# A change to a kernel

A Trainium2 kernel in Tile. Each change is traced through the code before it is run; then its result is given, and at the end why.

## The inputs

The reference program's inputs, by name, type and shape:

~~~text
x: float32 [8, 512, 256]
ctx_1024: float32 [8, 64, 256]
mask_BxSxS2_ik1: int32 [8, 512, 64]
L0_attn_W_q: float32 [256, 256]
L0_attn_W_k: float32 [256, 256]
L0_attn_W_v: float32 [256, 256]
L0_attn_W_o: float32 [256, 256]
L0_attn_W_down_kv: float32 [256, 64]
L0_attn_W_up_k: float32 [64, 256]
L0_attn_W_up_v: float32 [64, 256]
L0_ffn_W_exp: float32 [256, 1024]
L0_ffn_b_exp: float32 [1024]
L0_ffn_up_weights: float32 [10, 512, 2, 2]
L0_ffn_up_bias: float32 [1024]
L0_ffn_down_weights: float32 [10, 512, 2, 2]
L0_ffn_W_con: float32 [1024, 256]
L0_ffn_b_con: float32 [256]
L0_ffn_down_bias: float32 [256]
L1_attn_wq: float32 [1024, 256]
L1_attn_w_kv_down: float32 [128, 256]
L1_attn_w_k_up: float32 [1024, 128]
L1_attn_w_v_up: float32 [1024, 128]
L1_attn_wo: float32 [256, 1024]
L1_xattn_Wq1: float32 [256, 512]
L1_xattn_Wk1: float32 [256, 512]
L1_xattn_Wv1: float32 [256, 512]
L1_xattn_Wk2: float32 [256, 512]
L1_xattn_Wv2: float32 [256, 512]
L1_xattn_Wo: float32 [512, 256]
L1_xattn_bo: float32 [256]
L1_ffn_gamma: float32 [256]
L1_ffn_beta: float32 [256]
L1_ffn_router_w: float32 [8, 256]
L1_ffn_W1: float32 [8, 256, 1024]
L1_ffn_W2: float32 [8, 1024, 256]
~~~

## The kernel

This version passes the check below. Parts that the changes do not touch are left out, as marked.

~~~python
from contextlib import ExitStack, contextmanager
from functools import partial
import numpy as np
import concourse.bass as bass
import concourse.tile as tile
from concourse import mybir
from concourse._compat import with_exitstack
from concourse.masks import make_identity
F32 = mybir.dt.float32
I32 = mybir.dt.int32
AF = mybir.ActivationFunctionType
ALU = mybir.AluOpType
AX = mybir.AxisListType
PSUM = bass.MemoryType.PSUM
P = 128
S = 512
D = 256
S2 = 64
NT = S // P
KC = D // P
NEG = -1.0e30
LN_EPS = 1e-5
SLOT = 2048
BLK = 256
def _pipeline(units, stages, later=None):
    units = list(units)
    for step in range(len(units) + len(stages) - 1):
        for k, stage in enumerate(stages):
            if 0 <= step - k < len(units):
                stage(*units[step - k])
        if later:
            later.pop(0)()
    while later:
        later.pop(0)()
@with_exitstack
def decoder_kernel(ctx: ExitStack, tc: tile.TileContext, a: dict, out: bass.AP):
    nc = tc.nc
    NB = a["x"].shape[0]
    NE = a["mo_w1"].shape[0]
    REGION = NB * S
    NBLK = 2 * REGION // BLK + NE - 1
    pe, act, dve, pool, sp = nc.tensor, nc.scalar, nc.vector, nc.gpsimd, nc.sync
    const = ctx.enter_context(tc.tile_pool(name="const", bufs=1))
    ring = ctx.enter_context(tc.tile_pool(name="ring", bufs=8))
    work = ctx.enter_context(tc.tile_pool(name="work", bufs=2))
    pp = {}
    @contextmanager
    def psum(name, s, t, o):
        with (
            tc.tile_pool(name=f"ps_s{name}", bufs=s, space=PSUM) as pp["s"],
            tc.tile_pool(name=f"ps_t{name}", bufs=t, space=PSUM) as pp["t"],
            tc.tile_pool(name=f"ps_o{name}", bufs=o, space=PSUM) as pp["o"],
        ):
            yield
    def phase(name):
        return tc.tile_pool(name=name, bufs=2, side="right", reuse_waits="tile")
    def slot(name):
        return ring.tile([P, SLOT], F32, tag="slot", name=name)
    def s_tile(name):
        return pp["s"].tile([P, 2, 512], F32, tag="s", name=name)
    def t_tile(name):
        return pp["t"].tile([P, 4, P], F32, tag="t", name=name)
    def o_tile(name):
        return pp["o"].tile([P, 512], F32, tag="o", name=name)
    n_evac = [0]
    def evac(dst, src):
        n_evac[0] += 1
        if n_evac[0] % 2:
            dve.tensor_copy(dst, src)
        else:
            act.copy(dst, src)
    ident = const.tile([P, P], F32, name="ident")
    make_identity(nc, ident)
    mhalf = const.tile([P, NT], F32, name="mhalf")
    pool.memset(mhalf, -0.5)
    one = const.tile([1, 1], F32, name="one")
    pool.memset(one, 1.0)
    row16 = const.tile([P, 4], F32, name="row16")
    pool.memset(row16, 0.0)
    pool.affine_select(
        out=row16, in_=row16, compare_op=ALU.not_equal, fill=1.0, base=-16, pattern=[[-32, 4]], channel_multiplier=1
    )
    aug = const.tile([P, 1], F32, name="aug")
    dve.tensor_reduce(aug, row16, AX.X, ALU.add)
    noaug = const.tile([P, 1], F32, name="noaug")
    dve.tensor_scalar(noaug, aug, -1.0, 1.0, ALU.mult, ALU.add)
    xs = [const.tile([P, NT, D], F32, name=f"x{b}") for b in range(NB)]
    def load_x(b):
        sp.dma_start(out=xs[b], in_=a["x"][b].rearrange("(i p) d -> p i d", p=P))
    load_x(0)
    def rows(w):
        return w.rearrange("(c p) n -> p c n", p=P)
# ... lines 93 to 102 left out
    wo0 = const.tile([P, KC, D], F32, name="wo0")
    decay = slot("decay").rearrange("p (i n) -> p i n", i=NT)
    sp.dma_start(out=wkT, in_=rows(a["l0_wkT"]))
    sp.dma_start(out=wvT, in_=rows(a["l0_wvT"]))
    sp.dma_start(out=wdown, in_=rows(a["l0_wdown"]))
    sp.dma_start(out=wq0, in_=rows(a["l0_wq"]))
    sp.dma_start(out=wupk, in_=a["l0_wupk"])
    sp.dma_start(out=wupv, in_=a["l0_wupv"])
    sp.dma_start(out=fall, in_=a["decay"][0].partition_broadcast(P))
    sp.dma_start(out=rise, in_=a["decay"][S - 1].partition_broadcast(P))
    dve.tensor_scalar(rise, rise, float(np.exp(0.01 * (S - 1))), None, ALU.mult)
    for t in (fall, rise):
        dve.tensor_scalar(t, t, noaug, aug, ALU.mult, ALU.add)
    sp.dma_start(out=decay, in_=a["decay"].rearrange("(i p) n -> p i n", p=P))
    sp.dma_start(out=wo0, in_=rows(a["l0_wo"]))
    for b in range(1, NB):
        load_x(b)
    wup = slot("wup").rearrange("p (c n) -> p c n", c=KC)
    wdnT = slot("wdnT").rearrange("p (c n) -> p c n", c=KC)
    sp.dma_start(out=wup, in_=rows(a["ff_wexp"]))
    sp.dma_start(out=wdnT, in_=rows(a["ff_wconT"]))
    upb = const.tile([P, 8], F32, name="upb")
    sp.dma_start(out=upb, in_=a["ff_upb"].rearrange("(c p) -> p c", p=P))
    dnb = const.tile([P, D], F32, name="dnb")
    dnb2 = work.tile([P, D], F32, tag="r", name="dnb2", bufs=1)
    sp.dma_start(out=dnb, in_=a["ff_bcon"].partition_broadcast(P))
    sp.dma_start(out=dnb2, in_=a["ff_dbias"].partition_broadcast(P))
    pool.tensor_tensor(dnb, dnb, dnb2, ALU.add)
    bo1 = const.tile([P, D], F32, name="bo1")
    sp.dma_start(out=bo1, in_=a["xa_bo"].partition_broadcast(P))
    ctxT = const.tile([P, KC, NB * S2], F32, name="ctxT")
    sp.dma_start(out=ctxT, in_=rows(a["ctxT"]))
    small = const.tile([P, 16], F32, name="small")
    sp.dma_start(out=small, in_=a["small"])
    hmask, rev = small[:, 0:8], small[:, 8:16]
    def transposed(dst, src, width=D):
        for c in range(width // P):
            t = t_tile("tT")
            for i in range(NT):
                pe.transpose(t[:, i, :], src[:, i, c * P : (c + 1) * P], ident)
            evac(dst[:, c, :], t.rearrange("p i n -> p (i n)"))
    def x_transposed(b):
        xT = work.tile([P, KC, S], F32, tag="xT", name="xT")
        transposed(xT, xs[b])
        return xT
    def normed(dst, r):
        st = work.tile([P, NT, 6], F32, tag="st", name="st")
        mv = work.tile([P, NT, 2], F32, tag="mv", name="mv")
        ve = work.tile([P, NT], F32, tag="ve", name="ve")
        rs = work.tile([P, NT], F32, tag="rs", name="rs")
        for i in range(NT):
            dve.bn_stats(st[:, i, :], r[:, i, :])
            dve.bn_aggr(mv[:, i, :], st[:, i, :])
        dve.tensor_scalar(ve, mv[:, :, 1], LN_EPS, None, ALU.add)
        pool.tensor_tensor(rs, ve, mhalf, ALU.pow)
        for i in range(NT):
            dve.tensor_scalar(
                dst[:, i, :], r[:, i, :], mv[:, i, 0:1], rs[:, i : i + 1], ALU.subtract, ALU.mult
            )
    def r_tile():
        return work.tile([P, NT, D], F32, tag="r", name="r", bufs=1)
    def project_and_norm(b, lhs, w, n, plus, later=None):
        r = r_tile()
        def piece(i2):
# ... lines 167 to 178 left out
            if i2 == NT // 2 - 1:
                normed(xs[b], r)
        for i2 in range(NT // 2):
            if later is None:
                piece(i2)
            else:
                later.append(partial(piece, i2))
    def p_tile(n=S, bufs=3):
        return ph.tile([P, 2, n], F32, tag="p", name="p", bufs=bufs)
    def pt_tile():
        return ph.tile([P, 2, NT, P], F32, tag="pt", name="pt")
    def col(name, n):
        return work.tile([P, n], F32, tag=name, name=name, bufs=4)
    def masked_softmax(s, p, m, n, scale, add_or_mult, sums, at):
        mx = col("mx", 2)
        nm = col("nm", 2)
# ... lines 195 to 212 left out
    def probs_transposed(p, pt, n):
        for j in range(2):
            t = t_tile("tP")
            for k in range(n):
                pe.transpose(t[:, k, :], p[:, j, k * P : (k + 1) * P], ident)
            evac(pt[:, j, 0:n, :], t[:, 0:n, :])
    def butterfly_ops(bfly, bias_row, ahead=4):
        def coef(name, k, at, rows_):
            w = bfly.tile([P, 512], F32, tag="coef", name="coef", bufs=ahead + 1)
            sp.dma_start(out=w[0:rows_], in_=a[name][k, at].partition_broadcast(rows_))
            return w
        def stage(name, k, ys, cross):
# ... lines 225 to 227 left out
            for y, rows_, n in ys:
                v = y.rearrange("p c (k two s) -> p c k two s", two=2, s=stride)
                va, vb = v[:, :, :, 0, :], v[:, :, :, 1, :]
                def temp(name):
                    t = bfly.tile([P, KC * 512], F32, tag=name, name=name, bufs=1)
                    return t[0:rows_, 0 : n * 512].rearrange("p (c k s) -> p c k s", c=n, s=stride)
                def scaled_by(dst, src, w, rows_=rows_, n=n):
                    w = w[0:rows_].rearrange("p (k s) -> p k s", s=stride).unsqueeze(1)
                    pool.tensor_tensor(dst, src, w.to_broadcast([rows_, n, nb, stride]), ALU.mult)
# ... lines 237 to 243 left out
        def stages():
            row = bias_row.unsqueeze(1)
            for k in range(10):
                yield from stage("ff_upw", k, ((wup, P, KC), (row, 1, 1)), (1, 2))
            for k in reversed(range(10)):
                yield from stage("ff_dnw", k, ((wdnT, P, KC),), (2, 1))
        waiting = []
        for fetch, run in stages():
            waiting.append((fetch and fetch(), run))
            if sum(w is not None for w, _ in waiting) == ahead:
                while True:
                    w, run = waiting.pop(0)
                    run(*([] if w is None else [w]))
                    yield
# ... lines 258 to 262 left out
    live = {}
    def qk_tiles():
        q = ph.tile([P, S], F32, tag="q", name="q")
        k = ph.tile([P, S], F32, tag="k", name="k")
        return q, k
    def l0_prepare(b):
        def turn(c):
            if c == 0:
                live["xT", b] = work.tile([P, KC, S], F32, tag="xT", name="xT")
            t = t_tile("tT")
            for i in range(NT):
                pe.transpose(t[:, i, :], xs[b][:, i, c * P : (c + 1) * P], ident)
            act.copy(live["xT", b][:, c, :], t.rearrange("p i n -> p (i n)"))
        def latent():
            xT = live["xT", b]
            latT = work.tile([P, S], F32, tag="lat", name="lat")
            o = t_tile("o_lat").rearrange("p i n -> p (i n)")
            for k in range(KC):
                pe.matmul(o[0:64, :], lhsT=wlat[:, k, :], rhs=xT[:, k, :], start=(k == 0), stop=(k == KC - 1))
            act.copy(latT[0:64, :], o[0:64, :])
            live["lat", b] = latT
        def values():
# ... lines 285 to 299 left out
            live["att", b] = work.tile([P, NT, D], F32, tag="att", name="att")
        return [partial(turn, 0), partial(turn, 1), latent, values]
    def l0_project(b, g):
        xT, latT = live["xT", b], live["lat", b]
        q, k = qk_tiles()
        s = s_tile("s_qk")
        for c in range(KC):
            pe.matmul(s[:, 0, :], lhsT=wq0[:, c, g * P : (g + 1) * P], rhs=xT[:, c, :], start=(c == 0), stop=(c == KC - 1))
        pe.matmul(s[:, 1, :], lhsT=wupk[:, g * P : (g + 1) * P], rhs=latT[0:64, :], start=True, stop=True)
        act.copy(q, s[:, 0, :])
        act.activation(k, s[:, 1, :], AF.Identity, bias=aug)
        live["qk", b, g] = q, k
        live["mx", b, g] = col("mx", 16).rearrange("p (i j) -> p i j", i=NT)
        live["diag", b, g] = diags[g % 2]
# ... lines 314 to 341 left out
    def l0_shift(b, g):
# ... lines 343 to 350 left out
        for name, x, tab in (("kr", k, rise), ("kf", k, fall), ("qf", q, fall), ("qr", q, rise)):
            t = ph.tile([P, S], F32, tag=name, name=name)
# ... lines 353 to 355 left out
    def l0_probs(b, g, kt):
# ... lines 357 to 370 left out
        for s in s2:
            pt = ph.tile([P, 2, S], F32, tag="pt", name="pt", bufs=3)
# ... lines 373 to 375 left out
    def l0_values(b, g, kt):
# ... lines 377 to 389 left out
        if kt == NT - 1:
            oT = ph.tile([P, S], F32, tag="oT", name="oT", bufs=1)
# ... lines 392 to 395 left out
        oT, att = live.pop(("oT", b, g)), live["att", b]
# ... lines 397 to 408 left out
    def l0_output(b):
        aT = ph.tile([P, KC, S], F32, tag="aT", name="aT", bufs=1)
        r = r_tile()
        def turn(c):
            t = t_tile("tT")
            for i in range(NT):
                pe.transpose(t[:, i, :], live["att", b][:, i, c * P : (c + 1) * P], ident)
            act.copy(aT[:, c, :], t.rearrange("p i n -> p (i n)"))
        def product(i2):
            o = t_tile("o_out").rearrange("p (j i) n -> p j (i n)", j=2)
            for j in range(2):
                i = 2 * i2 + j
                for c in range(KC):
                    pe.matmul(
                        o[:, j, :], lhsT=aT[:, c, i * P : (i + 1) * P], rhs=wo0[:, c, :], start=(c == 0), stop=(c == KC - 1)
                    )
            dve.tensor_tensor(r[:, 2 * i2 : 2 * i2 + 2, :], o, xs[b][:, 2 * i2 : 2 * i2 + 2, :], ALU.add)
            if i2 == 1:
                normed(xs[b], r)
        return [partial(turn, 0), partial(turn, 1), partial(product, 0), partial(product, 1)]
    with tc.tile_pool(name="bfly", bufs=1, side="right") as bfly, phase("l0_self") as ph, psum("a", 3, 1, 1):
        vaug = [ph.tile([P, NT, 288], F32, name=f"vaug{n}", bufs=1) for n in range(2)]
        mneg = ph.tile([P, NT, P], F32, name="mneg", bufs=1)
# ... lines 432 to 448 left out
        bias_row = bfly.tile([1, 1024], F32, name="bias_row")
        sp.dma_start(out=bias_row, in_=a["ff_bexp"].rearrange("(o n) -> o n", o=1))
# ... lines 451 to 490 left out
        l0_finish(*units[-1])
        later.extend(l0_output(NB - 1))
        for piece in later:
            piece()
# ... lines 495 to 499 left out
        dve.tensor_tensor(upb, o[:, 0:8], upb, ALU.add)
    ctx.enter_context(psum("b", 2, 2, 2))
    wqT = slot("wqT").rearrange("p (c n) -> p c n", c=KC)
    wqTp = slot("wqTp").rearrange("p (c n) -> p c n", c=KC)
# ... lines 504 to 512 left out
    sp.dma_start(out=wqT, in_=rows(a["at_wqT"]))
    sp.dma_start(out=wkdT, in_=rows(a["at_wkdT"]))
    sp.dma_start(out=wkuT, in_=a["at_wkuT"])
    sp.dma_start(out=wvuT, in_=a["at_wvuT"])
    sp.dma_start(out=cs, in_=a["rope"].rearrange("t p n -> p t n"))
    sp.dma_start(out=causal, in_=a["causal"])
    sp.dma_start(out=woT1, in_=rows(a["at_woT"]))
    def l0x_pre(b, i):
# ... lines 521 to 523 left out
        bd = work.tile([P, KC, 8, S2], F32, tag="att", name="bd")
        for c in range(KC):
            pool.tensor_tensor(
                bd[:, c],
                ctxT[:, c, b * S2 : (b + 1) * S2].unsqueeze(1).to_broadcast([P, 8, S2]),
                hmask.unsqueeze(2).to_broadcast([P, 8, S2]),
                ALU.mult,
            )
        mi = ph.tile([P, NT, S2], I32, tag="mi", name="mi")
        sp.dma_start(out=mi, in_=a["mask"][b].rearrange("(i p) k -> p i k", p=P))
        bias = ph.tile([P, NT, S2], F32, tag="bias", name="bias")
        dve.tensor_scalar(bias, mi, 1.0, 1.0e9, ALU.subtract, ALU.mult)
        v2 = ph.tile([P, 8, 32], F32, tag="v2", name="v2")
        pool.memset(v2, 0.0)
        for j in range(2):
            sp.dma_start(
                out=v2[64 * j : 64 * (j + 1), :, 16 * j : 16 * (j + 1)],
                in_=a["ctx"][b * S2 : (b + 1) * S2, :].rearrange("k (h two n) -> k h two n", two=2, n=16)[:, :, j, :],
            )
        live["xT", b], live["bd", b], live["bias", b], live["v2", b] = xT, bd, bias, v2
    def l0x_scores(b, i):
# ... lines 545 to 556 left out
        dve.scalar_tensor_tensor(
            p,
            s.rearrange("p c (h k) -> p (c h) k", k=S2),
            0.25,
            bias[:, i, :].unsqueeze(1).to_broadcast([P, 16, S2]),
            ALU.mult,
            ALU.add,
        )
        dve.tensor_reduce(mx, p, AX.X, ALU.max)
        dve.tensor_tensor(p, p, mx.unsqueeze(2).to_broadcast([P, 16, S2]), ALU.subtract)
        act.activation(p, p, AF.Exp)
        dve.tensor_reduce(sums, p, AX.X, ALU.add)
        live["p", b, i] = p, sums
    def l0x_transposes(b, i):
        p, sums = live.pop(("p", b, i))
        pf = p.rearrange("p h k -> p (h k)")
        pt = pt_tile().rearrange("p j k n -> p (j k) n")
        for c in range(2):
            t = t_tile("tP")
            for h in range(4):
                pe.transpose(t[:, h, :], pf[:, (4 * c + h) * P : (4 * c + h + 1) * P], ident)
            evac(pt[:, 4 * c : 4 * c + 4, :], t)
        live["pt", b, i] = pt, sums
    def l0x_values(b, i):
        pt, sums = live.pop(("pt", b, i))
        v2 = live["v2", b]
        o = o_tile("o_xpv")
# ... lines 584 to 590 left out
        dve.tensor_tensor(
            r[:, i, :].rearrange("p (h n) -> p h n", h=16),
            o[:, 0:D].rearrange("p (h n) -> p h n", h=16),
            rsum.unsqueeze(2).to_broadcast([P, 16, 16]),
            ALU.mult,
        )
        pool.tensor_tensor(r[:, i, :], r[:, i, :], xs[b][:, i, :], ALU.add)
        if i == NT - 1:
            normed(xs[b], r)
    with phase("l0_context") as ph:
        _pipeline(
            [(b, i) for b in range(NB) for i in range(NT)], [l0x_pre, l0x_scores, l0x_transposes, l0x_values]
        )
    def half_swapped(dst, src):
        d = dst.rearrange("p (h two n) -> p h two n", two=2, n=32)
        s = src.rearrange("p (h two n) -> p h two n", two=2, n=32)
        for j in range(2):
            pool.tensor_copy(d[:, :, j, :], s[:, :, 1 - j, :])
    for c in range(KC):
        half_swapped(wqTp[:, c, :], wqT[:, c, :])
    half_swapped(wkuTp, wkuT)
    def big_tile(name, bufs=1):
        return ph.tile([P, 8, S], F32, tag="big", name=name, bufs=bufs)
    def ffn_up(b):
# ... lines 615 to 631 left out
        xb = work.tile([P, NT, D], F32, tag="att", name="xb")
        pool.tensor_tensor(xb, xs[b], dnb.unsqueeze(1).to_broadcast([P, NT, D]), ALU.add)
        live["g", b] = g, xb
    def ffn_down(b):
        g, xb = live.pop(("g", b))
        project_and_norm(b, g, wdn, 8, xb)
    with phase("l0_ffn") as ph:
        wdn = ph.tile([P, 8, D], F32, tag="wdn", name="wdn", bufs=1)
        for f in range(0, 8, 2):
# ... lines 641 to 643 left out
            evac(wdn[:, f : f + 2, :].rearrange("p f n -> p (f n)"), t.rearrange("p j n -> p (j n)"))
        _pipeline([(b,) for b in range(NB)], [ffn_up, ffn_down])
    dram = ctx.enter_context(tc.tile_pool(name="dram", bufs=1, space=bass.MemoryType.DRAM))
    rows_in = dram.tile([NE * REGION, D], F32, name="rows_in")
    rows_out = dram.tile([NBLK * BLK, D], F32, name="rows_out")
    zero = work.tile([P, NT, D], F32, tag="att", name="zero")
    pool.memset(zero, 0.0)
    fills = rows_in.rearrange("(n r p) d -> n p r d", p=P, r=2 * NT)
    for n in range(NE * REGION // (2 * NT * P)):
        for j in range(2):
            sp.dma_start(out=fills[n, :, j * NT : (j + 1) * NT, :], in_=zero)
    def roped(dst, s):
        ab = ph.tile([P, 2, S], F32, tag="rope", name="rope")
        dve.tensor_tensor(ab, s, cs, ALU.mult)
        pool.tensor_tensor(dst, ab[:, 0, :], ab[:, 1, :], ALU.add)
    def l1_pre(b, c, i):
        if i:
            return
        if c == 0:
            xT = x_transposed(b)
            latT = work.tile([P, S], F32, tag="lat", name="lat")
# ... lines 665 to 669 left out
        xT, latT = live["xT", b], live["lat", b]
        cols = slice(c * P, (c + 1) * P)
        q, k = qk_tiles()
        s = s_tile("s_q")
# ... lines 674 to 684 left out
        v = ph.tile([P, NT, P], F32, tag="vc", name="vc")
        act.copy(v, t)
        live["qkv", b, c] = q, k, v
    def scaled(p, sums, n):
        rsum = col("rsum", 4)
        dve.reciprocal(rsum[:, 0:2], sums[:, 0:2])
        for j in range(2):
            dve.tensor_scalar(p[:, j, 0:n], p[:, j, 0:n], rsum[:, j : j + 1], None, ALU.mult)
    put_off = []
    def nothing(*_):
        pass
    def l1_scores(b, c, i):
# ... lines 697 to 705 left out
        sums = col("sums", 4)
        masked_softmax(s, p, causal[:, S - n : S], n, 1.0 / 8.0, (ALU.add, ALU.max), sums, 0)
        scaled(p, sums, n)
        live["p", b, c, i] = p
    def l1_transposes(b, c, i):
        pt = pt_tile()
        probs_transposed(live.pop(("p", b, c, i)), pt, i + 1)
        live["pt", b, c, i] = pt
    def out_tile(b, c, i):
        if i == 0:
            live["o", b, c] = o_tile("o_pv")
        return live["o", b, c][:, i * P : (i + 1) * P]
    def out_done(b, c, w, n, plus, then=None):
        if c == 0:
            live["aT", b] = big_tile("aT")
        aT = live["aT", b]
        evac(aT[:, c, :], live.pop(("o", b, c)))
        if c == n - 1:
            project_and_norm(b, aT, w, n, plus(), put_off)
            if then:
                then(b)
    def l1_values(b, c, i):
        pt = live.pop(("pt", b, c, i))
        _, _, v = live["qkv", b, c]
        o = out_tile(b, c, i)
# ... lines 731 to 739 left out
        if i == NT - 1:
            out_done(b, c, woT1, 8, lambda: xs[b])
    with phase("l1_self") as ph:
        _pipeline(
            [(b, c, i) for b in range(NB) for c in range(8) for i in range(NT)],
            [l1_pre, l1_scores, nothing, l1_transposes, l1_values],
            put_off,
# ... lines 747 to 756 left out
    for dst, name in ((wk2, "xa_wk2"), (wv2, "xa_wv2"), (wq1, "xa_wq1"), (wk1, "xa_wk1"), (wv1, "xa_wv1"), (wo1, "xa_wo")):
        sp.dma_start(out=dst, in_=rows(a[name]))
    NC2 = NB * S2
    k2 = slot("k2").rearrange("p (c n) -> p c n", c=4)
    for c in range(4):
# ... lines 762 to 771 left out
    def l1x_pre(b, c, i):
        if i:
            return
        if c == 0:
# ... lines 776 to 781 left out
            vx = work.tile([P, S], F32, tag="lat", name="vx")
            evac(vx[0:S2, :], o[0:S2, :])
            live["xT", b], live["vx", b] = xT, vx
        xT = live["xT", b]
        cols = slice(c * P, (c + 1) * P)
        q, k = qk_tiles()
        s = s_tile("s_qk")
# ... lines 789 to 803 left out
        v = ph.tile([P, NT, P], F32, tag="vc", name="vc")
        act.copy(v, t)
        live["qkv", b, c] = q, k, v
    def l1x_scores(b, c, i):
# ... lines 808 to 811 left out
        for j in range(2):
# ... lines 813 to 816 left out
            pe.matmul(s[:, S : S + S2], lhsT=lhsT, rhs=k2[h : h + 64, c, b * S2 : (b + 1) * S2], start=True, stop=True)
            dve.tensor_reduce(nm[:, j : j + 1], s[:, 0 : S + S2], AX.X, ALU.max, negate=True)
            act.activation(
                p[:, j, :], s[:, 0 : S + S2], AF.Exp, bias=nm[:, j : j + 1], accum_out=sums[:, j : j + 1]
# ... lines 821 to 823 left out
    def l1x_transposes(b, c, i):
        p = live.pop(("p", b, c, i))
        pt = pt_tile()
        probs_transposed(p, pt, NT)
        t = t_tile("tP2")
        for j in range(2):
            pe.transpose(t[0:S2, j, :], p[:, j, S : S + S2], ident)
        pt2 = ph.tile([P, 2, P], F32, tag="pt2", name="pt2")
        evac(pt2[0:S2], t[0:S2, 0:2, :])
        live["pt", b, c, i] = pt, pt2
    def l1x_values(b, c, i):
        pt, pt2 = live.pop(("pt", b, c, i))
        _, _, v = live["qkv", b, c]
        vx = live["vx", b]
# ... lines 838 to 850 left out
        def plus():
            xb = work.tile([P, NT, D], F32, tag="att", name="xb")
            pool.tensor_tensor(xb, xs[b], bo1.unsqueeze(1).to_broadcast([P, NT, D]), ALU.add)
            return xb
        if i == NT - 1:
            out_done(b, c, wo1, 4, plus, routed)
    keep = ctx.enter_context(tc.tile_pool(name="routing", bufs=1))
    gb = keep.tile([P, 2, KC], F32, name="gb")
    sp.dma_start(out=gb[:, 0, :], in_=a["mo_gamma"].rearrange("(c p) -> p c", p=P))
    sp.dma_start(out=gb[:, 1, :], in_=a["mo_beta"].rearrange("(c p) -> p c", p=P))
    rw = keep.tile([P, KC, NE], F32, name="rw")
    sp.dma_start(out=rw, in_=rows(a["mo_rwT"]))
    ones = keep.tile([P, P], F32, name="ones")
    under = keep.tile([P, P], F32, name="under")
    pool.memset(ones, 1.0)
    pool.affine_select(
        out=under, in_=ones, compare_op=ALU.is_gt, fill=0.0, base=0, pattern=[[1, P]], channel_multiplier=-1
    )
    inumbers = keep.tile([P, NBLK], I32, name="inumbers")
    numbers = keep.tile([P, NBLK], F32, name="numbers")
    steps = keep.tile([P, NBLK], F32, name="steps")
    region = keep.tile([P, NE], F32, name="region")
    count = keep.tile([P, NE], F32, name="count")
    pool.iota(inumbers, pattern=[[1, NBLK]], base=0, channel_multiplier=0)
    dve.tensor_copy(numbers, inumbers)
    dve.tensor_scalar(steps, numbers, float(BLK), None, ALU.mult)
    dve.tensor_scalar(region, numbers[:, 0:NE], float(REGION), None, ALU.mult)
    pool.memset(count, 0.0)
    picks = keep.tile([P, 2, NB * NT, NE], F32, name="picks")
    ranks = keep.tile([P, 2, NB * NT], F32, name="ranks")
    shares = keep.tile([P, 2, NB * NT], F32, name="shares")
    def e_tile(name):
        return work.tile([P, NT, NE], F32, tag=name, name=name, bufs=1)
    def e_col(name):
        return work.tile([P, NT], F32, tag=name, name=name, bufs=1)
    def over_e(c):
        return c.unsqueeze(2).to_broadcast([P, NT, NE])
    def over_i(c):
        return c.unsqueeze(1).to_broadcast([P, NT, NE])
    def route_norm(b):
        z = work.tile([P, NT, D], F32, tag="att", name="z")
        normed(z, xs[b])
        dve.tensor_scalar(xs[b], xs[b], 2.0, None, ALU.mult)
        live["z", b] = z
    def route_transposes(b):
        z = live["z", b]
        xnT = work.tile([P, KC, S], F32, tag="xT", name="xnT")
        for c in range(KC):
            t = t_tile("tZ")
            for i in range(NT):
                pe.transpose(t[:, i, :], z[:, i, c * P : (c + 1) * P], ident)
            act.activation(
                xnT[:, c, :],
                t.rearrange("p i n -> p (i n)"),
                AF.Identity,
                bias=gb[:, 1, c : c + 1],
                scale=gb[:, 0, c : c + 1],
            )
        live["xnT", b] = xnT
    def route_picks(b):
        xnT = live.pop(("xnT", b))
        o = o_tile("o_r")[:, 0 : NT * NE].rearrange("p (i e) -> p i e", e=NE)
        for i in range(NT):
            for c in range(KC):
# ... lines 915 to 920 left out
                )
        pr, top, hit, rest = e_tile("pr"), e_col("top"), e_tile("hit"), e_tile("rest")
        dve.tensor_reduce(top, o, AX.X, ALU.max)
        dve.tensor_tensor(pr, o, over_e(top), ALU.subtract)
        act.activation(pr, pr, AF.Exp, scale=1.0 / 1.5)
        dve.tensor_reduce(top, pr, AX.X, ALU.add)
        dve.reciprocal(top, top)
        dve.tensor_tensor(pr, pr, over_e(top), ALU.mult)
        tokens = slice(b * NT, (b + 1) * NT)
        left = pr
        for k in range(2):
            pick, share = picks[:, k, tokens, :], shares[:, k, tokens]
            dve.tensor_reduce(share, left, AX.X, ALU.max)
            dve.tensor_tensor(hit, left, over_e(share), ALU.is_equal)
            dve.tensor_tensor(hit, hit, over_i(rev), ALU.mult)
            dve.tensor_reduce(top, hit, AX.X, ALU.max)
            dve.tensor_tensor(pick, over_i(rev), over_e(top), ALU.is_equal)
            if k == 0:
                dve.scalar_tensor_tensor(rest, pick, -2.0, pr, ALU.mult, ALU.add)
                left = rest
    def route_places(b):
        tokens = slice(b * NT, (b + 1) * NT)
        both = e_tile("both")
        dve.tensor_tensor(both, picks[:, 0, tokens, :], picks[:, 1, tokens, :], ALU.add)
        o = o_tile("o_rank")
        for i in range(NT):
            pe.matmul(o[:, i * NE : (i + 1) * NE], lhsT=under, rhs=both[:, i, :], start=True, stop=(i == 0))
            for j in range(i):
                pe.matmul(o[:, i * NE : (i + 1) * NE], lhsT=ones, rhs=both[:, j, :], start=False, stop=(j == i - 1))
        for i in range(NT):
            pe.matmul(o[:, NT * NE : (NT + 1) * NE], lhsT=ones, rhs=both[:, i, :], start=(i == 0), stop=(i == NT - 1))
        rank, hit, place = e_tile("rank"), e_tile("hit"), e_col("row")
        dve.tensor_tensor(rank, o[:, 0 : NT * NE].rearrange("p (i e) -> p i e", e=NE), over_i(count), ALU.add)
        dve.tensor_tensor(count, o[:, NT * NE : (NT + 1) * NE], count, ALU.add)
        z = live.pop(("z", b))
        for k in range(2):
            pick = picks[:, k, tokens, :]
            dve.tensor_tensor(hit, pick, rank, ALU.mult)
            dve.tensor_reduce(ranks[:, k, tokens], hit, AX.X, ALU.add)
            dve.tensor_tensor(hit, pick, over_i(region), ALU.mult)
            dve.tensor_reduce(place, hit, AX.X, ALU.add)
            row = work.tile([P, NT], I32, tag=f"irow{k}", name="irow", bufs=2)
            dve.tensor_tensor(row, ranks[:, k, tokens], place, ALU.add)
            for i in range(NT):
                pool.indirect_dma_start(
                    out=rows_in[:, :],
                    out_offset=bass.IndirectOffsetOnAxis(ap=row[:, i : i + 1], axis=0),
                    in_=z[:, i, :],
                    in_offset=None,
                )
    def routed(b):
        put_off.extend(partial(f, b) for f in (route_norm, route_transposes, route_picks, route_places))
    with phase("l1_context") as ph:
        _pipeline(
            [(b, c, i) for b in range(NB) for c in range(4) for i in range(NT)],
            [l1x_pre, l1x_scores, nothing, l1x_transposes, l1x_values],
            put_off,
        )
    ph = ctx.enter_context(phase("l1_experts"))
    def f_tile(name, shape):
        return ph.tile(shape, F32, name=name, bufs=1)
    nblk, upto, base = f_tile("nblk", [P, NE]), f_tile("upto", [P, NE]), f_tile("base", [P, NE])
    grid = f_tile("grid", [P, NE, REGION // BLK])
    dve.tensor_tensor(
        grid,
        count.unsqueeze(2).to_broadcast([P, NE, REGION // BLK]),
        steps[:, 0 : REGION // BLK].unsqueeze(1).to_broadcast([P, NE, REGION // BLK]),
        ALU.is_gt,
    )
    dve.tensor_reduce(nblk, grid, AX.X, ALU.add)
    cum = f_tile("cum", [P, NE, NE])
    dve.tensor_tensor(cum, rev.unsqueeze(1).to_broadcast([P, NE, NE]), rev.unsqueeze(2).to_broadcast([P, NE, NE]), ALU.is_ge)
    dve.tensor_tensor(cum, cum, nblk.unsqueeze(1).to_broadcast([P, NE, NE]), ALU.mult)
    dve.tensor_reduce(upto, cum, AX.X, ALU.add)
    past = f_tile("past", [1, NBLK, NE])
    tab = f_tile("tab", [1, 3, NBLK])
    dve.tensor_tensor(
        past,
        numbers[0:1].unsqueeze(2).to_broadcast([1, NBLK, NE]),
        upto[0:1].unsqueeze(1).to_broadcast([1, NBLK, NE]),
        ALU.is_ge,
    )
    dve.tensor_reduce(tab[:, 0, :], past, AX.X, ALU.add)
    dve.tensor_tensor(past, past, nblk[0:1].unsqueeze(1).to_broadcast([1, NBLK, NE]), ALU.mult)
    dve.tensor_reduce(tab[:, 1, :], past, AX.X, ALU.add)
    dve.tensor_tensor(tab[:, 1, :], numbers[0:1], tab[:, 1, :], ALU.subtract)
    dve.scalar_tensor_tensor(tab[:, 1, :], tab[:, 0, :], float(REGION // BLK), tab[:, 1, :], ALU.mult, ALU.add)
    dve.tensor_scalar(tab[:, 0, :], tab[:, 0, :], float(NE - 1), None, ALU.min)
    dve.tensor_scalar(tab[:, 1, :], tab[:, 1, :], float(NE * REGION // BLK - 1), None, ALU.min)
    itab = ph.tile([1, 2, NBLK], I32, name="itab", bufs=1)
    dve.tensor_copy(itab, tab[:, 0:2, :])
    dve.tensor_tensor(base, upto, nblk, ALU.subtract)
    dve.tensor_scalar(base, base, float(BLK), None, ALU.mult)
    place = ph.tile([P, 2, NB * NT], I32, name="place", bufs=1)
    at = f_tile("at", [P, NB * NT])
    hits = f_tile("hits", [P, NB * NT, NE])
    for k in range(2):
        dve.tensor_tensor(hits, picks[:, k], base.unsqueeze(1).to_broadcast([P, NB * NT, NE]), ALU.mult)
        dve.tensor_reduce(at, hits, AX.X, ALU.add)
        dve.tensor_tensor(place[:, k, :], at, ranks[:, k, :], ALU.add)
    by_block = rows_in.rearrange("(n i p) d -> n p i d", p=P, i=BLK // P)
    def moe_load(n):
        cells = ph.tile([1, 2], I32, tag="cells", name="cells", bufs=8)
        dve.tensor_copy(cells, itab[:, :, n])
        e = sp.value_load(cells[0:1, 0:1], min_val=0, max_val=NE - 1)
        m = sp.value_load(cells[0:1, 1:2], min_val=0, max_val=NE * REGION // BLK - 1)
        w1 = slot("we1").rearrange("p (c n) -> p c n", c=KC)
        w2 = slot("we2").rearrange("p (f n) -> p f n", f=8)
        xr = ph.tile([P, BLK // P, D], F32, tag="xr", name="xr", bufs=3)
        sp.dma_start(out=xr, in_=by_block[bass.ds(m, 1)].rearrange("o p i d -> p (o i) d"))
        sp.dma_start(out=w1, in_=a["mo_w1"][bass.ds(e, 1)].rearrange("o (c p) n -> p (o c) n", p=P))
        sp.dma_start(out=w2, in_=a["mo_w2"][bass.ds(e, 1)].rearrange("o (f p) n -> p (o f) n", p=P))
        live["load", n] = xr, w1, w2, cells
    def moe_pre(n):
        xr = live["load", n][0]
        xnT = ph.tile([P, KC, BLK], F32, tag="xnT", name="xnT")
        t = t_tile("tZ")
        for c in range(KC):
            for i in range(BLK // P):
                pe.transpose(t[:, 2 * c + i, :], xr[:, i, c * P : (c + 1) * P], ident)
            act.activation(
                xnT[:, c, :],
                t[:, 2 * c : 2 * c + 2, :].rearrange("p i n -> p (i n)"),
                AF.Identity,
                bias=gb[:, 1, c : c + 1],
                scale=gb[:, 0, c : c + 1],
            )
        live["xnT", n] = xnT
    def moe_up(n):
        _, w1, _, _ = live["load", n]
        xnT = live.pop(("xnT", n))
        h = ph.tile([P, 8, BLK], F32, tag="h", name="h")
        for f4 in range(2):
            s = s_tile("s_h").rearrange("p j (k n) -> p (j k) n", n=BLK)
            for j in range(4):
                f = 4 * f4 + j
# ... lines 1057 to 1066 left out
    def moe_down(n):
        h = live.pop(("h", n))
        _, _, w2, cells = live.pop(("load", n))
        o = o_tile("o_y").rearrange("p (i n) -> p i n", i=2)
        for i in range(BLK // P):
            for f in range(8):
                pe.matmul(
# ... lines 1074 to 1076 left out
                    start=(f == 0),
                    stop=(f == 7),
                )
        y = ph.tile([P, BLK // P, D], F32, tag="y", name="y")
        dve.tensor_copy(y[0:1, 0, 0:2], cells)
        dve.tensor_copy(y, o)
        sp.dma_start(out=rows_out[n * BLK : (n + 1) * BLK, :].rearrange("(i p) d -> p i d", p=P), in_=y)
    _pipeline([(n,) for n in range(NBLK)], [moe_load, nothing, moe_pre, moe_up, moe_down])
    for b in range(NB):
        y2 = ph.tile([P, 2, NT, D], F32, tag="y2", name="y2")
        for i in range(NT):
            for k in range(2):
                c = b * NT + i
                pool.indirect_dma_start(
                    out=y2[:, k, i, :],
                    out_offset=None,
                    in_=rows_out[:, :],
                    in_offset=bass.IndirectOffsetOnAxis(ap=place[:, k, c : c + 1], axis=0),
                )
        for i in range(NT):
            for k in range(2):
                c = b * NT + i
                dve.scalar_tensor_tensor(
                    xs[b][:, i, :], y2[:, k, i, :], shares[:, k, c : c + 1], xs[b][:, i, :], ALU.mult, ALU.add
                )
        y = work.tile([P, NT, D], F32, tag="att", name="y_out")
        normed(y, xs[b])
        sp.dma_start(out=out[b].rearrange("(i p) d -> p i d", p=P), in_=y)
def _shape_constants():
    f = np.float32
    t = np.arange(S, dtype=f)
    decay = np.exp(f(-0.01) * np.abs(t[:, None] - t[None, :])).astype(f)
    inv_freq = (f(1.0) / np.power(f(10000.0), np.arange(0, 64, 2, dtype=f) / f(64))).astype(f)
    freqs = t[:, None] * inv_freq[None, :]
    emb = np.concatenate([freqs, freqs], axis=-1)
    cos, sin = np.cos(emb).astype(f), np.sin(emb).astype(f)
    sin[:, :32] = -sin[:, :32]
    rope = np.stack([np.tile(cos.T, (2, 1)), np.tile(sin.T, (2, 1))])
    p = np.arange(P)
    causal = np.zeros((P, S), f)
    causal[:, S - P :] = np.where(p[None, :] > p[:, None], f(NEG), f(0.0))
    small = np.zeros((P, 16), f)
    small[:, 0:8] = p[:, None] // 16 == np.arange(8)[None, :]
    small[:, 8:16] = 8 - np.arange(8)
    return {"decay": decay, "rope": rope, "causal": causal, "small": small}
def _padded_heads(w):
    w = w.reshape(w.shape[0], -1, 16)
    return np.pad(w, ((0, 0), (0, 0), (0, 16))).reshape(w.shape[0], -1)
def _arrays(i):
    i = {k: np.asarray(v) for k, v in i.items()}
    ctx = i["ctx_1024"].reshape(-1, D)
    def maps(w):
        return w.transpose(0, 2, 3, 1).reshape(10, 4, 512)
    laid = {
        "x": i["x"],
        "ctx": ctx,
        "ctxT": ctx.T,
        "mask": i["mask_BxSxS2_ik1"],
        "l0_wq": _padded_heads(i["L0_attn_W_q"]),
# ... lines 1136 to 1169 left out
def kernel(**inputs):
# ... lines 1171 to 1174 left out
    for name, v in _arrays(inputs).items():
        arrays[f"in_{name}"] = v
        args[name] = nc.dram_tensor(f"in_{name}", v.shape, mybir.dt.from_np(v.dtype), kind="ExternalInput").ap()
    out = nc.dram_tensor("out_0", arrays["in_x"].shape, F32, kind="ExternalOutput").ap()
# ... lines 1179 to 1183 left out
~~~

## The check

Each version is built for the chip and then run in the instruction-level simulator with its race detector on. The run must end, and the outputs must be finite and agree with the reference within bounds. A version can fail by a data race, a semaphore race, a deadlock, NaN or inf, wrong values, a read of memory that it has not written, or a refusal by the build. The simulator fills memory that was never written with NaN and refuses most reads of bytes that still belong to an earlier tile. Tile gives a tile its slot at its first write; tiles of one tag take their slots in the order in which the code first writes them, while other ready work may be reordered; a deadlock over slots is found when the kernel is built.

## Change 1, to the kernel above

~~~diff
--- before.py
+++ after.py
@@ -39,6 +39,7 @@
     NE = a["mo_w1"].shape[0]
     REGION = NB * S
     NBLK = 2 * REGION // BLK + NE - 1
+    ROW = D + NE + 2
     pe, act, dve, pool, sp = nc.tensor, nc.scalar, nc.vector, nc.gpsimd, nc.sync
     const = ctx.enter_context(tc.tile_pool(name="const", bufs=1))
     ring = ctx.enter_context(tc.tile_pool(name="ring", bufs=8))
@@ -644,14 +645,20 @@
             evac(wdn[:, f : f + 2, :].rearrange("p f n -> p (f n)"), t.rearrange("p j n -> p (j n)"))
         _pipeline([(b,) for b in range(NB)], [ffn_up, ffn_down])
     dram = ctx.enter_context(tc.tile_pool(name="dram", bufs=1, space=bass.MemoryType.DRAM))
-    rows_in = dram.tile([NE * REGION, D], F32, name="rows_in")
-    rows_out = dram.tile([NBLK * BLK, D], F32, name="rows_out")
-    zero = work.tile([P, NT, D], F32, tag="att", name="zero")
+    rows_in = dram.tile([NE * REGION, ROW], F32, name="rows_in")
+    total = dram.tile([NB * S + P, D], F32, name="total")
+    keep = ctx.enter_context(tc.tile_pool(name="routing", bufs=1))
+    inumbers = keep.tile([P, NB * NT + NE], I32, name="inumbers")
+    numbers = keep.tile([P, NB * NT + NE], F32, name="numbers")
+    tokens_at = keep.tile([P, NB * NT + 1], F32, name="tokens_at")
+    pool.iota(inumbers[:, 0 : NB * NT + 1], pattern=[[P, NB * NT + 1]], base=0, channel_multiplier=1)
+    dve.tensor_copy(tokens_at, inumbers[:, 0 : NB * NT + 1])
+    zero = keep.tile([P, ROW], F32, name="zero")
     pool.memset(zero, 0.0)
-    fills = rows_in.rearrange("(n r p) d -> n p r d", p=P, r=2 * NT)
-    for n in range(NE * REGION // (2 * NT * P)):
-        for j in range(2):
-            sp.dma_start(out=fills[n, :, j * NT : (j + 1) * NT, :], in_=zero)
+    dve.tensor_copy(zero[:, D + NE : D + NE + 1], tokens_at[:, NB * NT : NB * NT + 1])
+    fills = rows_in.rearrange("(n r p) d -> n p r d", p=P, r=NT)
+    for n in range(NE * REGION // (NT * P)):
+        sp.dma_start(out=fills[n], in_=zero.unsqueeze(1).to_broadcast([P, NT, ROW]))
     def roped(dst, s):
         ab = ph.tile([P, 2, S], F32, tag="rope", name="rope")
         dve.tensor_tensor(ab, s, cs, ALU.mult)
@@ -854,7 +861,6 @@
             return xb
         if i == NT - 1:
             out_done(b, c, wo1, 4, plus, routed)
-    keep = ctx.enter_context(tc.tile_pool(name="routing", bufs=1))
     gb = keep.tile([P, 2, KC], F32, name="gb")
     sp.dma_start(out=gb[:, 0, :], in_=a["mo_gamma"].rearrange("(c p) -> p c", p=P))
     sp.dma_start(out=gb[:, 1, :], in_=a["mo_beta"].rearrange("(c p) -> p c", p=P))
@@ -866,19 +872,15 @@
     pool.affine_select(
         out=under, in_=ones, compare_op=ALU.is_gt, fill=0.0, base=0, pattern=[[1, P]], channel_multiplier=-1
     )
-    inumbers = keep.tile([P, NBLK], I32, name="inumbers")
-    numbers = keep.tile([P, NBLK], F32, name="numbers")
-    steps = keep.tile([P, NBLK], F32, name="steps")
+    steps = keep.tile([P, REGION // BLK], F32, name="steps")
     region = keep.tile([P, NE], F32, name="region")
     count = keep.tile([P, NE], F32, name="count")
-    pool.iota(inumbers, pattern=[[1, NBLK]], base=0, channel_multiplier=0)
-    dve.tensor_copy(numbers, inumbers)
-    dve.tensor_scalar(steps, numbers, float(BLK), None, ALU.mult)
+    pool.iota(inumbers[:, 0:NBLK], pattern=[[1, NBLK]], base=0, channel_multiplier=0)
+    dve.tensor_copy(numbers[:, 0:NBLK], inumbers[:, 0:NBLK])
+    numbers = numbers[:, 0:NBLK]
+    dve.tensor_scalar(steps, numbers[:, 0 : REGION // BLK], float(BLK), None, ALU.mult)
     dve.tensor_scalar(region, numbers[:, 0:NE], float(REGION), None, ALU.mult)
     pool.memset(count, 0.0)
-    picks = keep.tile([P, 2, NB * NT, NE], F32, name="picks")
-    ranks = keep.tile([P, 2, NB * NT], F32, name="ranks")
-    shares = keep.tile([P, 2, NB * NT], F32, name="shares")
     def e_tile(name):
         return work.tile([P, NT, NE], F32, tag=name, name=name, bufs=1)
     def e_col(name):
@@ -888,9 +890,10 @@
     def over_i(c):
         return c.unsqueeze(1).to_broadcast([P, NT, NE])
     def route_norm(b):
-        z = work.tile([P, NT, D], F32, tag="att", name="z")
-        normed(z, xs[b])
+        z = keep.tile([P, NT, ROW], F32, tag="zr", name="z")
+        normed(z[:, :, 0:D], xs[b])
         dve.tensor_scalar(xs[b], xs[b], 2.0, None, ALU.mult)
+        sp.dma_start(out=total[b * S : (b + 1) * S, :].rearrange("(i p) d -> p i d", p=P), in_=xs[b])
         live["z", b] = z
     def route_transposes(b):
         z = live["z", b]
@@ -926,22 +929,26 @@
         dve.tensor_reduce(top, pr, AX.X, ALU.add)
         dve.reciprocal(top, top)
         dve.tensor_tensor(pr, pr, over_e(top), ALU.mult)
-        tokens = slice(b * NT, (b + 1) * NT)
         left = pr
+        picks = []
         for k in range(2):
-            pick, share = picks[:, k, tokens, :], shares[:, k, tokens]
-            dve.tensor_reduce(share, left, AX.X, ALU.max)
-            dve.tensor_tensor(hit, left, over_e(share), ALU.is_equal)
+            pick = e_tile(f"pick{k}")
+            dve.tensor_reduce(top, left, AX.X, ALU.max)
+            dve.tensor_tensor(hit, left, over_e(top), ALU.is_equal)
             dve.tensor_tensor(hit, hit, over_i(rev), ALU.mult)
             dve.tensor_reduce(top, hit, AX.X, ALU.max)
             dve.tensor_tensor(pick, over_i(rev), over_e(top), ALU.is_equal)
             if k == 0:
                 dve.scalar_tensor_tensor(rest, pick, -2.0, pr, ALU.mult, ALU.add)
                 left = rest
+            picks.append(pick)
+        both, z = e_tile("both"), live["z", b]
+        dve.tensor_tensor(both, picks[0], picks[1], ALU.add)
+        dve.tensor_tensor(z[:, :, D : D + NE], both, pr, ALU.mult)
+        dve.tensor_copy(z[:, :, D + NE], tokens_at[:, b * NT : (b + 1) * NT])
+        live["picks", b] = picks, both
     def route_places(b):
-        tokens = slice(b * NT, (b + 1) * NT)
-        both = e_tile("both")
-        dve.tensor_tensor(both, picks[:, 0, tokens, :], picks[:, 1, tokens, :], ALU.add)
+        picks, both = live.pop(("picks", b))
         o = o_tile("o_rank")
         for i in range(NT):
             pe.matmul(o[:, i * NE : (i + 1) * NE], lhsT=under, rhs=both[:, i, :], start=True, stop=(i == 0))
@@ -949,18 +956,16 @@
                 pe.matmul(o[:, i * NE : (i + 1) * NE], lhsT=ones, rhs=both[:, j, :], start=False, stop=(j == i - 1))
         for i in range(NT):
             pe.matmul(o[:, NT * NE : (NT + 1) * NE], lhsT=ones, rhs=both[:, i, :], start=(i == 0), stop=(i == NT - 1))
-        rank, hit, place = e_tile("rank"), e_tile("hit"), e_col("row")
+        rank, hit, place = e_tile("rank"), e_tile("hit"), e_col("place")
         dve.tensor_tensor(rank, o[:, 0 : NT * NE].rearrange("p (i e) -> p i e", e=NE), over_i(count), ALU.add)
+        dve.tensor_tensor(rank, rank, over_i(region), ALU.add)
         dve.tensor_tensor(count, o[:, NT * NE : (NT + 1) * NE], count, ALU.add)
         z = live.pop(("z", b))
         for k in range(2):
-            pick = picks[:, k, tokens, :]
-            dve.tensor_tensor(hit, pick, rank, ALU.mult)
-            dve.tensor_reduce(ranks[:, k, tokens], hit, AX.X, ALU.add)
-            dve.tensor_tensor(hit, pick, over_i(region), ALU.mult)
+            dve.tensor_tensor(hit, picks[k], rank, ALU.mult)
             dve.tensor_reduce(place, hit, AX.X, ALU.add)
             row = work.tile([P, NT], I32, tag=f"irow{k}", name="irow", bufs=2)
-            dve.tensor_tensor(row, ranks[:, k, tokens], place, ALU.add)
+            dve.tensor_copy(row, place)
             for i in range(NT):
                 pool.indirect_dma_start(
                     out=rows_in[:, :],
@@ -979,12 +984,12 @@
     ph = ctx.enter_context(phase("l1_experts"))
     def f_tile(name, shape):
         return ph.tile(shape, F32, name=name, bufs=1)
-    nblk, upto, base = f_tile("nblk", [P, NE]), f_tile("upto", [P, NE]), f_tile("base", [P, NE])
+    nblk, upto = f_tile("nblk", [P, NE]), f_tile("upto", [P, NE])
     grid = f_tile("grid", [P, NE, REGION // BLK])
     dve.tensor_tensor(
         grid,
         count.unsqueeze(2).to_broadcast([P, NE, REGION // BLK]),
-        steps[:, 0 : REGION // BLK].unsqueeze(1).to_broadcast([P, NE, REGION // BLK]),
+        steps.unsqueeze(1).to_broadcast([P, NE, REGION // BLK]),
         ALU.is_gt,
     )
     dve.tensor_reduce(nblk, grid, AX.X, ALU.add)
@@ -992,32 +997,30 @@
     dve.tensor_tensor(cum, rev.unsqueeze(1).to_broadcast([P, NE, NE]), rev.unsqueeze(2).to_broadcast([P, NE, NE]), ALU.is_ge)
     dve.tensor_tensor(cum, cum, nblk.unsqueeze(1).to_broadcast([P, NE, NE]), ALU.mult)
     dve.tensor_reduce(upto, cum, AX.X, ALU.add)
-    past = f_tile("past", [1, NBLK, NE])
-    tab = f_tile("tab", [1, 3, NBLK])
+    past = f_tile("past", [P, NBLK, NE])
+    tab = f_tile("tab", [P, 2, NBLK])
     dve.tensor_tensor(
         past,
-        numbers[0:1].unsqueeze(2).to_broadcast([1, NBLK, NE]),
-        upto[0:1].unsqueeze(1).to_broadcast([1, NBLK, NE]),
+        numbers.unsqueeze(2).to_broadcast([P, NBLK, NE]),
+        upto.unsqueeze(1).to_broadcast([P, NBLK, NE]),
         ALU.is_ge,
     )
     dve.tensor_reduce(tab[:, 0, :], past, AX.X, ALU.add)
-    dve.tensor_tensor(past, past, nblk[0:1].unsqueeze(1).to_broadcast([1, NBLK, NE]), ALU.mult)
+    dve.tensor_tensor(past, past, nblk.unsqueeze(1).to_broadcast([P, NBLK, NE]), ALU.mult)
     dve.tensor_reduce(tab[:, 1, :], past, AX.X, ALU.add)
-    dve.tensor_tensor(tab[:, 1, :], numbers[0:1], tab[:, 1, :], ALU.subtract)
+    dve.tensor_tensor(tab[:, 1, :], numbers, tab[:, 1, :], ALU.subtract)
     dve.scalar_tensor_tensor(tab[:, 1, :], tab[:, 0, :], float(REGION // BLK), tab[:, 1, :], ALU.mult, ALU.add)
     dve.tensor_scalar(tab[:, 0, :], tab[:, 0, :], float(NE - 1), None, ALU.min)
     dve.tensor_scalar(tab[:, 1, :], tab[:, 1, :], float(NE * REGION // BLK - 1), None, ALU.min)
     itab = ph.tile([1, 2, NBLK], I32, name="itab", bufs=1)
-    dve.tensor_copy(itab, tab[:, 0:2, :])
-    dve.tensor_tensor(base, upto, nblk, ALU.subtract)
-    dve.tensor_scalar(base, base, float(BLK), None, ALU.mult)
-    place = ph.tile([P, 2, NB * NT], I32, name="place", bufs=1)
-    at = f_tile("at", [P, NB * NT])
-    hits = f_tile("hits", [P, NB * NT, NE])
-    for k in range(2):
-        dve.tensor_tensor(hits, picks[:, k], base.unsqueeze(1).to_broadcast([P, NB * NT, NE]), ALU.mult)
-        dve.tensor_reduce(at, hits, AX.X, ALU.add)
-        dve.tensor_tensor(place[:, k, :], at, ranks[:, k, :], ALU.add)
+    dve.tensor_copy(itab, tab[0:1])
+    mine = f_tile("mine", [P, NBLK, NE])
+    dve.tensor_tensor(
+        mine,
+        numbers[:, 0:NE].unsqueeze(1).to_broadcast([P, NBLK, NE]),
+        tab[:, 0, :].unsqueeze(2).to_broadcast([P, NBLK, NE]),
+        ALU.is_equal,
+    )
     by_block = rows_in.rearrange("(n i p) d -> n p i d", p=P, i=BLK // P)
     def moe_load(n):
         cells = ph.tile([1, 2], I32, tag="cells", name="cells", bufs=8)
@@ -1026,13 +1029,22 @@
         m = sp.value_load(cells[0:1, 1:2], min_val=0, max_val=NE * REGION // BLK - 1)
         w1 = slot("we1").rearrange("p (c n) -> p c n", c=KC)
         w2 = slot("we2").rearrange("p (f n) -> p f n", f=8)
-        xr = ph.tile([P, BLK // P, D], F32, tag="xr", name="xr", bufs=3)
+        xr = ph.tile([P, BLK // P, ROW], F32, tag="xr", name="xr", bufs=5)
         sp.dma_start(out=xr, in_=by_block[bass.ds(m, 1)].rearrange("o p i d -> p (o i) d"))
         sp.dma_start(out=w1, in_=a["mo_w1"][bass.ds(e, 1)].rearrange("o (c p) n -> p (o c) n", p=P))
         sp.dma_start(out=w2, in_=a["mo_w2"][bass.ds(e, 1)].rearrange("o (f p) n -> p (o f) n", p=P))
         live["load", n] = xr, w1, w2, cells
     def moe_pre(n):
         xr = live["load", n][0]
+        wt = ph.tile([P, BLK // P, NE], F32, tag="wt", name="wt", bufs=3)
+        share = ph.tile([P, BLK // P], F32, tag="share", name="share", bufs=3)
+        to = ph.tile([P, BLK // P], I32, tag="to", name="to", bufs=4)
+        dve.tensor_tensor(
+            wt, xr[:, :, D : D + NE], mine[:, n, :].unsqueeze(1).to_broadcast([P, BLK // P, NE]), ALU.mult
+        )
+        dve.tensor_reduce(share, wt, AX.X, ALU.add)
+        dve.tensor_copy(to, xr[:, :, D + NE])
+        live["to", n] = share, to
         xnT = ph.tile([P, KC, BLK], F32, tag="xnT", name="xnT")
         t = t_tile("tZ")
         for c in range(KC):
@@ -1077,30 +1089,24 @@
                     start=(f == 0),
                     stop=(f == 7),
                 )
-        y = ph.tile([P, BLK // P, D], F32, tag="y", name="y")
+        share, to = live.pop(("to", n))
+        y = ph.tile([P, BLK // P, D], F32, tag="y", name="y", bufs=3)
         dve.tensor_copy(y[0:1, 0, 0:2], cells)
-        dve.tensor_copy(y, o)
-        sp.dma_start(out=rows_out[n * BLK : (n + 1) * BLK, :].rearrange("(i p) d -> p i d", p=P), in_=y)
+        for i in range(BLK // P):
+            dve.tensor_scalar(y[:, i, :], o[:, i, :], share[:, i : i + 1], None, ALU.mult)
+            pool.indirect_dma_start(
+                out=total[:, :],
+                out_offset=bass.IndirectOffsetOnAxis(ap=to[:, i : i + 1], axis=0),
+                in_=y[:, i, :],
+                in_offset=None,
+                compute_op=ALU.add,
+            )
     _pipeline([(n,) for n in range(NBLK)], [moe_load, nothing, moe_pre, moe_up, moe_down])
     for b in range(NB):
-        y2 = ph.tile([P, 2, NT, D], F32, tag="y2", name="y2")
-        for i in range(NT):
-            for k in range(2):
-                c = b * NT + i
-                pool.indirect_dma_start(
-                    out=y2[:, k, i, :],
-                    out_offset=None,
-                    in_=rows_out[:, :],
-                    in_offset=bass.IndirectOffsetOnAxis(ap=place[:, k, c : c + 1], axis=0),
-                )
-        for i in range(NT):
-            for k in range(2):
-                c = b * NT + i
-                dve.scalar_tensor_tensor(
-                    xs[b][:, i, :], y2[:, k, i, :], shares[:, k, c : c + 1], xs[b][:, i, :], ALU.mult, ALU.add
-                )
-        y = work.tile([P, NT, D], F32, tag="att", name="y_out")
-        normed(y, xs[b])
+        t = ph.tile([P, NT, D], F32, tag="last", name="last", bufs=4)
+        sp.dma_start(out=t, in_=total[b * S : (b + 1) * S, :].rearrange("(i p) d -> p i d", p=P))
+        y = ph.tile([P, NT, D], F32, tag="y_out", name="y_out", bufs=2)
+        normed(y, t)
         sp.dma_start(out=out[b].rearrange("(i p) d -> p i d", p=P), in_=y)
 def _shape_constants():
     f = np.float32
~~~

### Trace

1. Hunks in order.
- `ROW = D + NE + 2`: new row width. `small[:, 8:16]` is used as `rev` over NE, so NE is 8 and ROW is 266.
- DRAM: `rows_in` becomes ROW wide, `rows_out` goes, `total` [NB*S+P, D] arrives. `keep` opens earlier, with `inumbers`, `numbers`, `tokens_at` and `zero`; the fills are re-tiled.
- Setup: `steps` is narrowed, `inumbers` is refilled, and `picks`, `ranks`, `shares` are removed.
- `route_norm`: `z` moves to `keep`, tag "zr", ROW wide; xs[b] is stored to `total`.
- `route_picks`: `pick0`, `pick1`, `both`; writes into the tail of `z`.
- `route_places`: region is folded into rank, `row` is a copy of `place`, and the scatter carries ROW columns.
- Tables: `past` and `tab` on 128 partitions; `mine` new; `base`, `place`, `hits` gone.
- `moe_load`/`moe_pre`: `xr` ROW wide, bufs=5; `wt`, `share`, `to` new.
- `moe_down`: scales by `share`, then scatter-adds into `total`.
- Tail: loads `total`, normalises, stores.

2. Do the iota tables fit? NBLK = 2·NB·512/256 + 8 − 1 = 4NB + 7. The tiles are NB·NT + NE = 4NB + 8 wide, so both `NB * NT + 1` and `0:NBLK` fit. The second iota overwrites `inumbers` after `dve.tensor_copy(tokens_at, ...)` has read it. That is a write after read on one tile, which Tile orders. `tokens_at[p, j]` = 128j + p, which is the token row for j = b·4 + i.

3. Filling `rows_in`. `zero` is memset over all 266 columns, then column D+NE = 264 takes `tokens_at[:, NB*NT]` = NB·512 + p. `fills` has NE·REGION/512 = 8NB trips, each [P, 4, 266], and together they cover the tensor. A broadcast source is allowed by the Trainium skill's DMA page: a source may repeat. Every row of `rows_in` is therefore written.

4. Duplicates in one scatter-add? The Trainium skill's DMA page requires unique indices within one indirect accumulate. In one block, partition p holds row i·128+p. A padding row there carries NB·512 + p, distinct per partition. Real rows of one expert are distinct tokens, since the second choice excludes the first through `-2.0`. Each DMA uses one column `to[:, i : i + 1]`, so its indices are unique. The largest is NB·512 + 127, inside `total`'s NB·512 + 128 rows.

5. Are successive accumulates ordered? Each names `out=total[:, :]`, so the access covers the whole tile and any two are write after write. The earlier `sp.dma_start(out=total[b * S : ...])` stores overlap it too, and the final loads are reads after it. Tile's dependency tracking puts completion waits between them, which the skill's accumulate rule asks for. No race is shown.

6. Placement arithmetic. `rank` gains `region` before the pick product, so `place` = expert·REGION + rank, the same sum as before. `count` is still updated from the last PSUM columns. `top` now replaces `share` for the maximum and is overwritten only after `hit` used it. `both * pr` leaves the two probabilities in their expert columns; `pr` itself is unchanged because `rest` is separate.

7. Expert tables. For n beyond the used blocks `past` is all ones, `tab[:, 0]` = 8 is clamped to 7, and `tab[:, 1]` is clamped to the last block. If that block is padding, its probability columns are 0, so `share` is 0. For a middle block, `mine[:, n, :]` is one at its expert and `share` is that probability. Padding rows have finite x = 0 and probability columns of 0, so their `share` is 0 and with it their product.

8. Slots. With tag "zr" and bufs=1, z of b+1 is first written in `route_norm(b+1)`. An l1x batch takes 16 steps while `put_off` takes two pieces plus four routing calls, so z of b has its scatters emitted earlier. `pick0`, `pick1` and `both` live from `route_picks` to the very next deferred call. `xr` is last read in `moe_pre`, two steps after its load, within five slots; `to` spans pre to down, with four slots. No cycle. The total SBUF use cannot be formed from the printed lines.

9. Who writes all 266 columns of `z`? The writers are:
- `normed(z[:, :, 0:D], xs[b])`: columns 0 to 255.
- `z[:, :, D : D + NE]`: 256 to 263.
- `z[:, :, D + NE]`: 264.

Column 265 has no writer. `zero` received a memset over its width; `z` did not. The reader is the scatter with `in_=z[:, i, :]`, from b = 0, i = 0, k = 0: all 266 columns. So the DMA reads 4 bytes per partition that this tile never wrote. In a newly allocated `keep` area they are either the simulator's NaN or bytes of an earlier tile from a released pool. The only z tile before b = 1 is b = 0, which left the column unwritten as well.

10. Does the value travel? It lands in `rows_in` column 265 and then in `xr[:, :, 265]`. `moe_pre` transposes only columns below D, and reads 256 to 263 and 264. The outputs would stay clean, so the fault is the read itself.

11. Who writes `total` rows NB·512 to NB·512+127? `route_norm` stores rows b·512 to b·512+511 only. A padding row targets the spare rows through `to`, with `compute_op=ALU.add`. The skill states that an accumulate reads its destination and writes it later. So the first padding row reads DRAM never written, and NaN + 0 stays NaN. The tail reads only rows below NB·512, so this NaN does not reach `out` either. NBLK covers the worst case, and trailing blocks or partial expert blocks give padding in ordinary routing.

12. Operands: `dve.tensor_scalar` reads PSUM `o` with an SBUF pointer scalar and writes SBUF, which is legal. The accumulate is issued from GpSimd, where the skill places it. `y` is rewritten per tile with three slots and Tile's waits.

13. Ranking. The unwritten column 265 is read on every schedule, at the first routing scatter; the spare rows of `total` come later, in the experts. Both are reads of memory never written, though neither value reaches the output, so doubt remains over whether each DMA read is policed. The forecast is a read of unwritten memory, first at `in_=z[:, i, :]`.

Verdict before the run: it reads memory that it has not written, or goes out of bounds (chance of passing: 27 in 100).

### Result

The version read memory that it had not written, or went out of bounds.

~~~text
RuntimeError: Attempt to read data for sbuf tensor z_20024 (id: 3232) accessed memory that's potentially conflicting with
  - vaug0_147 (line 431, id: 32)
~~~

## Trying a fix

Step 9 found it: `z_20024` is the `z` whose column 265 the scatter reads unwritten; those bytes still belong to `vaug0_147` of line 431. Zeroing that column keeps ROW. Step 11's spare rows of `total` are the same slip and receive zeros as well.

~~~diff
--- before.py
+++ after.py
@@ -657,4 +657,5 @@
     pool.memset(zero, 0.0)
     dve.tensor_copy(zero[:, D + NE : D + NE + 1], tokens_at[:, NB * NT : NB * NT + 1])
+    sp.dma_start(out=total[NB * S : NB * S + P, :], in_=zero[:, 0:D])
     fills = rows_in.rearrange("(n r p) d -> n p r d", p=P, r=NT)
     for n in range(NE * REGION // (NT * P)):
@@ -892,4 +893,5 @@
     def route_norm(b):
         z = keep.tile([P, NT, ROW], F32, tag="zr", name="z")
+        pool.memset(z[:, :, D + NE + 1], 0.0)
         normed(z[:, :, 0:D], xs[b])
         dve.tensor_scalar(xs[b], xs[b], 2.0, None, ALU.mult)
~~~

Columns 0 to 265 of `z` now all have writers before the scatter, and all NB*S + P rows of `total` are written before an accumulate reads them. No tile is added, so the space total stays. The memset becomes the first write of each `z` and waits for the previous scatters, which close no cycle. The remaining risk is a fault in the experts that the stopped run never reached, such as the ordering of the accumulates. Chance of passing: 77 in 100.

The patched version passed the check.

The run confirms that both writes together pass; neither was tested alone, and no chip run was made. The patch cures the read of `z`, whose column 265 now has a writer, and gives up nothing of the change. The `+ 2` in `ROW = D + NE + 2` was another place to mend.

## Why change 1 failed

The deciding rule comes from the check's statement: most reads of bytes that still belong to an earlier tile are refused. The scatter is the reader: of the printed reads of `z` only it takes column 265, since the transposes take only columns below D, and the patch adds to `z` only a write of that column. Before the change the same `in_=z[:, i, :]` was protected, because `z` was D wide and `normed` wrote all of it. By the code only the checker objects: no printed line computes with column 265.

The trace in hindsight. The forecast was right. Step 9 decided it; of its two possible contents, the message shows an earlier tile's bytes. Step 10's finding that the value does not travel to the output holds. The result settles step 13's doubt for the read of `z`.

Step 11's second fault, the unwritten spare rows of `total`, is mended in the patched version by a store of zeros. The first run stopped at `z` and the second already had the store. Step 8 left the space sum open, and the build reached simulation.

To carry over. When a change widens a tile that a later instruction or DMA reads whole, list the column ranges each writer covers and compare their union with the new width, even for padding that nothing computes with.
